# A change to a kernel

A Trainium2 kernel in Tile for eight cores. Each change is traced through the code before it is run; then its result is given, and at the end why.

## The inputs

From the reference program:

~~~python
kernel_name = 'mk_recurrent_d1_jaxref_r8_50cd53'
~~~

The reference program's inputs, by name, type and shape, before any split over the cores:

~~~text
L0_attn_hidden_states: bfloat16 [8, 512, 128]
L0_attn_Wq: bfloat16 [256, 128]
L0_attn_bq: bfloat16 [256]
L0_attn_Wk: bfloat16 [256, 128]
L0_attn_bk: bfloat16 [256]
L0_attn_Wv: bfloat16 [256, 128]
L0_attn_bv: bfloat16 [256]
L0_attn_Wo: bfloat16 [128, 256]
L0_attn_bo: bfloat16 [128]
L0_ffn_wq: bfloat16 [128, 128]
L0_ffn_wk: bfloat16 [128, 128]
L0_ffn_wv: bfloat16 [128, 128]
L0_ffn_wp: bfloat16 [128, 128]
L0_ffn_wo: bfloat16 [128, 128]
L0_ffn_ln1_g: bfloat16 [128]
L0_ffn_ln1_b: bfloat16 [128]
L0_ffn_ln2_g: bfloat16 [128]
L0_ffn_ln2_b: bfloat16 [128]
L0_ffn_sel_w: bfloat16 [128, 32]
L0_ffn_keys: bfloat16 [32, 128, 128]
L0_ffn_values: bfloat16 [32, 128, 128]
~~~

## The kernel

This version passes the check below. Lines that stand in the diff are not repeated here, as marked.

~~~python
import numpy as np
import concourse.bass as bass
import concourse.tile as tile
from concourse import mybir
F32 = mybir.dt.float32
F16 = mybir.dt.float16
BF16 = mybir.dt.bfloat16
ALU = mybir.AluOpType
AF = mybir.ActivationFunctionType
AX = mybir.AxisListType
S, D, H, E = 512, 128, 16, 32
NF = 59
NKEEP = 54
R_Q = 2 * NF
R_M = R_Q + 8
SHIFT = 70.0
R_OK = 1e33
def input_shard_spec():
    return {"L0_attn_hidden_states": (("core_a", "core_b", "hbm"), None, None)}
def _tables():
    f = 1.0 / 10000.0 ** (np.arange(0, D, 2, dtype=np.float64) / D)
    low = f[NKEEP:]
    n = NF - NKEEP
    lo2, hi2 = low[-1] ** 2, low[0] ** 2
    th = np.cos((2 * np.arange(n) + 1) * np.pi / (2 * n))
    nodes2 = (lo2 + hi2) / 2 + (hi2 - lo2) / 2 * th
    nodes = np.sqrt(nodes2)
    L = np.ones((n, len(low)))
    for a in range(n):
        for c in range(n):
            if c != a:
                L[a] *= (low**2 - nodes2[c]) / (nodes2[a] - nodes2[c])
    fr = np.concatenate([f[:NKEEP], nodes])
    csin = np.zeros((NF, 64))
    ccos = np.zeros((NF, 64))
    csin[:NKEEP, :NKEEP] = ccos[:NKEEP, :NKEEP] = np.eye(NKEEP)
    ccos[NKEEP:, NKEEP:] = L
    csin[NKEEP:, NKEEP:] = L * low[None, :] / nodes[:, None]
    mg = np.zeros((128, 2, 128))
    mg[:64, 0, :NF] = csin.T
    mg[64:, 0, NF:R_Q] = ccos.T
    mg[64:, 1, :NF] = ccos.T
    mg[:64, 1, NF:R_Q] = -csin.T
    ident_q = np.zeros((128, 2, 128))
    for g in range(4):
        for d in range(8):
            ident_q[32 * g + d, 0, R_Q + d] = 1.0
    tok = (4 * np.arange(128)[None, :] + np.arange(4)[:, None]).reshape(-1)
    ang = fr[:, None] * tok[None, :]
    phi = np.zeros((128, S))
    phi[:NF], phi[NF:R_Q] = np.sin(ang), np.cos(ang)
    phi[R_M] = 1.0
    rc = np.zeros((128, S))
    rs = np.zeros((128, S))
    rc[:NF] = rc[NF:R_Q] = np.cos(ang)
    rs[:NF] = rs[NF:R_Q] = np.sin(ang)
    rc[R_Q : R_Q + 8] = 1.0
    rot = np.concatenate([np.stack([rc[:, 256 * h : 256 * h + 256], rs[:, 256 * h : 256 * h + 256]], 1) for h in (0, 1)], 1)
    return mg, ident_q, phi, rot
def kernel(tc, ins, outs):
    nc = tc.nc
    out = outs[0]
    mg, ident_q, phi, rot_np = _tables()
    mgf = mg.reshape(128, 256)
    mg_hi = mgf.astype(np.float16)
    mg_lo = (mgf - mg_hi.astype(np.float64)).astype(np.float16)
    c_16 = nc.inline_tensor(
        np.concatenate([np.eye(128), mg_hi, mg_lo, ident_q.reshape(128, 256)], axis=1).astype(np.float16), name="c_16"
    )
    c_id32 = nc.inline_tensor(np.eye(128).astype(np.float32), name="c_id32")
    c_rot = nc.inline_tensor(rot_np.astype(np.float32).reshape(128, 1024), name="c_rot")
    c_phi = nc.inline_tensor(phi.astype(np.float16), name="c_phi")
    A = lambda n: ins["L0_attn_" + n]
    W = lambda n: ins["L0_ffn_" + n]
    v, s, g, t = nc.vector, nc.scalar, nc.gpsimd, nc.tensor
    sc8 = float(1.0 / np.sqrt(8.0))
    sc128 = float(1.0 / np.sqrt(128.0))
    with (
# ... lines 79 to 87 stand in the diff
        nc.sync.dma_start(out=x[:], in_=A("hidden_states").rearrange("o (p f) d -> p (o f) d", f=4))
        wraw = {n: cp.tile([128, 128], BF16, name="raw_" + n) for n in ("wq", "wk", "wp", "wv", "wo")}
        s.dma_start(out=wraw["wp"][:], in_=W("wp")[:, :])
        c16 = cp.tile([128, 896], F16, name="c16")
        s.dma_start(out=c16[:], in_=c_16[:, :])
        id16 = c16[:, 0:128]
        for n in ("wk", "wq"):
            s.dma_start(out=wraw[n][:], in_=W(n)[:, :])
        vecs = cp.tile([128, 4], BF16, name="vecs")
        ld = nc.sync.dma_start
        for k, n in enumerate(("ln1_g", "ln1_b")):
            ld(out=vecs[:, k : k + 1], in_=W(n).rearrange("(p o) -> p o", o=1))
        id32t = cp.tile([128, 128], F32, name="id32")
        id32 = id32t[:]
        ld(out=id32, in_=c_id32[:, :])
        kst = [cp.tile([128, 4, S], F16, name=f"kst{q}") for q in range(4)]
        aw = cp.tile([128, 3, 2, 128], BF16, name="aw")
        for k, n in enumerate(("Wq", "Wk")):
            ld(out=aw[:, k], in_=A(n).rearrange("(h p) d -> p h d", h=2))
        abq = cp.tile([128, 2, 2], BF16, name="abq")
        ld(out=abq[:, 0, :], in_=A("bq").rearrange("(h p) -> p h", h=2))
        ld(out=kst[0][:], in_=c_phi[:, :].unsqueeze(1).to_broadcast([128, 4, S]))
        rot = cp.tile([128, 2, 2, 256], F32, name="rot")
        rv = c_rot[:, :].rearrange("p (h a b) -> p h a b", h=2, a=2)
        ld(out=rot[:, 0], in_=rv[:, 0])
        ld(out=wraw["wv"][:], in_=W("wv")[:, :])
        ld(out=aw[:, 2], in_=A("Wv").rearrange("(h p) d -> p h d", h=2))
        awo = cp.tile([128, 2, 128], BF16, name="awo")
        ld(out=awo[:], in_=A("Wo").rearrange("d (h e) -> d h e", h=2))
# ... lines 117 to 135 stand in the diff
            v.bn_stats(st6[:, b, :], x[:, b, :])
        for b in range(4):
            v.bn_aggr(mv[:, b, :], st6[:, b, :])
        r12 = cp.tile([128, 2, 4], F32, name="r12")
        s.activation(r12[:, 1, :], mv[:, :, 1], AF.Ln, bias=epst[:, 1:2], scale=1.0 + 1e-5)
# ... lines 141 to 258 stand in the diff
            v.reciprocal(rc_[:], sm)
            v.tensor_mul(
                acc[:, 2 * hf : 2 * hf + 2, 4 * q : 4 * q + 4, :], pv[:, :, :, 0:8],
                rc_[:].unsqueeze(3).to_broadcast([128, 2, 4, 8]),
            )
        def unsafe(hf):
            mx = wk.tile([128, 1], F32, name="mx")
            v.tensor_reduce(mx[:], sums[:, hf].rearrange("p q k -> p (q k)"), axis=AX.X, op=ALU.max)
            ps = psa.tile([1, 128], F32, name="mx_ps", tag="a")
            mc_ = wk.tile([128, 1], F32, name="mc_")
            v.tensor_scalar(mc_[:], mx[:], R_OK, None, op0=ALU.is_ge)
            t.transpose(ps[:], mc_[:], id32)
            fl = cp.tile([1, 1], mybir.dt.int32, name=f"fl{hf}")
            v.tensor_reduce(fl[:], ps[:], axis=AX.X, op=ALU.max)
            return fl
        def exact_if(hf, fl):
            flag = nc.values_load(fl[0:1, 0:1], min_val=0, max_val=1, skip_runtime_bounds_check_because="is_ge gives 0 or 1")
# ... lines 276 to 319 stand in the diff
            for h in range(2):
                t.matmul(ps[:, 128:129], aw[:, 1, h, :], abq[:, 0, h : h + 1], start=h == 0, stop=h == 1)
            mc = cp.tile([128, 128], F16, name="mc")
# ... lines 323 to 339 stand in the diff
            ncw = cp.tile([128, 128], F16, name="ncw")
            s.activation(ncw[:], ps[:], AF.Copy)
            ps = psm.tile([1, 128], F32, name="bo_ps", tag="m")
            for h in range(2):
                t.matmul(ps[:], abq[:, 1, h : h + 1], wot[:, h, :], start=h == 0, stop=False)
# ... lines 345 to 356 stand in the diff
            for c in range(2):
                ps = pst.tile([128, 2, S], F32, name="sc_ps", tag="st")
                for k in range(2):
                    b = 2 * c + k
                    t.matmul(ps[:, k, :], tt[:, 128 * b : 128 * (b + 1)], xnt[:], start=True, stop=True)
                nmc = wk.tile([128, 2], F32, name="nmc")
                v.tensor_reduce(nmc[:], ps[:], axis=AX.X, op=ALU.max, negate=True)
                v.tensor_scalar(nm[:, 2 * c : 2 * c + 2], nmc[:], sc128, None, op0=ALU.mult)
# ... lines 365 to 370 stand in the diff
                for k in range(2):
# ... lines 372 to 382 stand in the diff
        src = cp.tile([128, 4, 128], F32, name="src")
# ... lines 384 to 400 stand in the diff
                v.bn_stats(st2[:, b, :], src[:, 2 * hf + b, :])
            for b in range(2):
                v.bn_aggr(mv2[:, b, :], st2[:, b, :])
# ... lines 404 to 409 stand in the diff
            ps = psa.tile([128, 256], F32, name="z2_ps", tag="a")
# ... lines 411 to 421 stand in the diff
            top = wk.tile([128, 2, 8], F32, name="top")
            for b in range(2):
                v.max(top[:, b, :], lg[:, b, :])
            v.tensor_scalar(ex[:], ex[:], 1.0, None, op0=ALU.add)
            v.reciprocal(ex[:], ex[:])
# ... lines 427 to 432 stand in the diff
            gt = wk.tile([E, 256], F16, name="gt")
            v.tensor_copy(gt[:], gt_ps[:])
            gd = gds[hf]
            nc.sync.dma_start(out=gd[:, :], in_=gt[:])
            for q in range(4):
# ... lines 438 to 465 stand in the diff
            v.tensor_scalar(sg_[:], ff[:], -80.0, None, op0=ALU.max)
            s.activation(sg_[:], sg_[:], AF.Exp, scale=-1.0)
            v.tensor_mul(ff[:], ff[:], sout[:, bs])
            v.tensor_scalar(sg_[:], sg_[:], 1.0, None, op0=ALU.add)
# ... lines 470 to 519 stand in the diff
            for hf in range(2):
                inc = cc.remote_dma_broadcast_einops(every[hf][:], mine[hf][:], remote_sem=cc.sems[hf], repeat="R p f -> S p R f")
                cc.wait_inc(cc.sems[hf], inc, acquire=[every[hf][:]])
                nc.sync.dma_start(
                    out=ov[:, :, 2 * hf : 2 * hf + 2, :].rearrange("p r f d -> p r (f d)"), in_=every[hf][:]
                )
~~~

## The check

Each version is built for the chip and then run in the instruction-level simulator with its race detector on. The run must end, and the outputs must be finite and agree with the reference within bounds. A version can fail by a data race, a semaphore race, a deadlock, NaN or inf, wrong values, a read of memory that it has not written, or a refusal by the build. The simulator fills memory that was never written with NaN and refuses most reads of bytes that still belong to an earlier tile. Tile gives a tile its slot at its first write; tiles of one tag take their slots in the order in which the code first writes them, while other ready work may be reordered; a deadlock over slots is found when the kernel is built.

## Change 1, to the kernel above

~~~diff
--- before.py
+++ after.py
@@ -79,9 +79,11 @@
         tc.sbuf_pool(name="const", bufs=1) as cp,
         tc.sbuf_pool(name="work", bufs=3) as wk,
         tc.sbuf_pool(name="pbuf", bufs=4) as pb,
+        tc.sbuf_pool(name="fallback", bufs=1) as fb,
         tc.psum_pool(name="ps_a", bufs=2) as psa,
         tc.psum_pool(name="ps_st", bufs=2) as pst,
         tc.psum_pool(name="ps_m", bufs=2) as psm,
+        tc.manual_schedule(engines={mybir.EngineType.PE, mybir.EngineType.DVE, mybir.EngineType.Activation, mybir.EngineType.Pool}),
     ):
         s.preload_act_table_set("natural_log_exp_and_others")
         x = cp.tile([128, 4, 128], BF16, name="x")
@@ -117,19 +119,24 @@
         ld(out=abq[:, 1, :], in_=A("bv").rearrange("(h p) -> p h", h=2))
         abo = cp.tile([1, 128], BF16, name="abo")
         ld(out=abo[:], in_=A("bo").rearrange("(o d) -> o d", o=1))
-        wpsp = cp.tile([128, 4, 4, 32], BF16, name="wpsp")
-        v.memset(wpsp[:], 0.0)
-        v.tensor_copy(wpsp[:, :, :, 0:8], wraw["wp"][:].rearrange("p (t g d) -> p t g d", t=4, g=4))
-        wsp = cp.tile([128, 4, 4, 32], F16, name="wsp")
-        g.memset(wsp[:], 0.0)
-        g.tensor_copy(wsp[:, :, :, 0:8], wraw["wq"][:].rearrange("p (t g d) -> p t g d", t=4, g=4))
         epst = cp.tile([128, 2], F32, name="epst")
         v.memset(epst[:, 0:1], 1e-5)
         v.memset(epst[:, 1:2], 1e-10)
+        wpsp = cp.tile([128, 4, 4, 32], BF16, name="wpsp")
+        v.memset(wpsp[:], 0.0)
+        wsp = cp.tile([128, 4, 4, 32], F16, name="wsp")
+        g.memset(wsp[:], 0.0)
         ones = cp.tile([1, 128], BF16, name="ones")
         g.memset(ones[:], 1.0)
         vaug = cp.tile([128, 4, H, 9], F16, name="vaug")
         g.memset(vaug[:], 1.0)
+        w16 = cp.tile([128, 3, 128], F16, name="w16")
+        idb = cp.tile([128, 128], BF16, name="idb")
+        vecf = cp.tile([128, 4], F32, name="vecf")
+        g.tensor_copy(wpsp[:, :, :, 0:8], wraw["wp"][:].rearrange("p (t g d) -> p t g d", t=4, g=4))
+        g.tensor_copy(w16[:, 0, :], wraw["wk"][:])
+        g.tensor_copy(wsp[:, :, :, 0:8], wraw["wq"][:].rearrange("p (t g d) -> p t g d", t=4, g=4))
+        g.tensor_copy(idb[:], id16)
         st6 = wk.tile([128, 4, 6], F32, name="st6")
         mv = cp.tile([128, 4, 2], F32, name="mv")
         for b in range(4):
@@ -141,118 +148,128 @@
         s.activation(r12[:, 0, :], mv[:, :, 1], AF.Ln, bias=epst[:, 0:1])
         s.activation(r12[:], r12[:], AF.Exp, scale=-0.5)
         wg = cp.tile([128, 4, 2, 128], F16, name="wg")
-        for q in range(4):
-            ps = psm.tile([128, 256], F32, name="wg_ps", tag="m")
+        wgp = []
+        def wg_mm(q):
+            ps = (psa if q < 2 else psm).tile([128, 256], F32, name="wg_ps", tag="a" if q < 2 else "m")
             w = wpsp[:, q].rearrange("p g d -> p (g d)")
             t.matmul(ps[:], w, c16[:, 128:384], start=True, stop=False)
             t.matmul(ps[:], w, c16[:, 384:640], start=False, stop=True)
-            v.tensor_add(wg[:, q].rearrange("p a c -> p (a c)"), ps[:], c16[:, 640:896])
+            wgp.append(ps)
+        def wg_add(q):
+            v.tensor_add(wg[:, q].rearrange("p a c -> p (a c)"), wgp[q][:], c16[:, 640:896])
+        wg_mm(0)
+        wg_mm(1)
         z = cp.tile([128, 4, 128], F32, name="z")
-        xn = cp.tile([128, 4, 128], F32, name="xn")
         xn16 = cp.tile([128, 4, 128], F16, name="xn16")
+        nmr = cp.tile([128, 4], F32, name="nmr")
+        zt_ps = psm.tile([128, S], F32, name="zt_ps", tag="m")
         for b in range(4):
             v.tensor_scalar(z[:, b, :], x[:, b, :], mv[:, b, 0:1], r12[:, 1, b : b + 1], op0=ALU.subtract, op1=ALU.mult)
-        vecf = cp.tile([128, 4], F32, name="vecf")
+            t.transpose(zt_ps[:, 128 * b : 128 * (b + 1)], z[:, b, :], id32)
         v.tensor_copy(vecf[:, 0:2], vecs[:, 0:2])
-        zt_ps = psa.tile([128, S], F32, name="zt_ps", tag="a")
-        for b in range(4):
-            t.transpose(zt_ps[:, 128 * b : 128 * (b + 1)], z[:, b, :], id32)
+        v.scalar_tensor_tensor(nmr[:], mv[:, :, 0], -1.0, r12[:, 0, :], op0=ALU.mult, op1=ALU.mult)
         x1h = cp.tile([128, S], F16, name="x1h")
         x1f = cp.tile([128, S], F32, name="x1f")
         x1l = cp.tile([128, S], F16, name="x1l")
+        wg_add(0)
         s.activation(x1h[:], zt_ps[:], AF.Identity, scale=vecf[:, 0:1], bias=vecf[:, 1:2])
         v.tensor_scalar(x1f[:], zt_ps[:], vecf[:, 0:1], vecf[:, 1:2], op0=ALU.mult, op1=ALU.add)
         v.tensor_sub(x1l[:], x1f[:], x1h[:])
-        nmr = cp.tile([128, 4], F32, name="nmr")
-        v.scalar_tensor_tensor(nmr[:], mv[:, :, 0], -1.0, r12[:, 0, :], op0=ALU.mult, op1=ALU.mult)
+        wg_add(1)
         for b in range(4):
             s.activation(xn16[:, b, :], x[:, b, :], AF.Identity, scale=r12[:, 0, b : b + 1], bias=nmr[:, b : b + 1])
-        w16 = cp.tile([128, 3, 128], F16, name="w16")
-        g.tensor_copy(w16[:, 0, :], wraw["wk"][:])
-        g.tensor_copy(w16[:, 1, :], wraw["wv"][:])
-        kt_ps = psm.tile([128, S], F32, name="kt_ps", tag="m")
-        t.matmul(kt_ps[:], w16[:, 0, :], x1h[:], start=True, stop=False)
-        t.matmul(kt_ps[:], w16[:, 0, :], x1l[:], start=False, stop=True)
         kt = cp.tile([128, S], F16, name="kt")
-        s.activation(kt[:], kt_ps[:], AF.Copy)
+        qt = [cp.tile([128, S], F16, name=f"qt{q}") for q in range(4)]
+        selw = cp.tile([128, E], BF16, name="selw")
+        sel16 = cp.tile([128, E], F16, name="sel16")
         def k_rows(q):
             for j in range(4):
                 h = 4 * q + j
                 ld(out=kst[q][R_Q : R_Q + 8, j, :], in_=kt[8 * h : 8 * h + 8, :])
-        def load_rest():
-            for q in range(1, 4):
-                ld(out=kst[q][:], in_=c_phi[:, :].unsqueeze(1).to_broadcast([128, 4, S]))
-                k_rows(q)
-            ld(out=rot[:, 1], in_=rv[:, 1])
-            for k, n in enumerate(("ln2_g", "ln2_b")):
-                ld(out=vecs[:, 2 + k : 3 + k], in_=W(n).rearrange("(p o) -> p o", o=1))
-            ld(out=selw[:], in_=W("sel_w")[:, :])
-            ld(out=wraw["wo"][:], in_=W("wo")[:, :])
-            v.tensor_copy(vecf[:, 2:4], vecs[:, 2:4])
-            g.tensor_copy(w16[:, 2, :], wraw["wo"][:])
-            g.tensor_copy(sel16[:], selw[:])
-        selw = cp.tile([128, E], BF16, name="selw")
-        sel16 = cp.tile([128, E], F16, name="sel16")
-        k_rows(0)
-        qt = [cp.tile([128, S], F16, name=f"qt{q}") for q in range(4)]
-        for q in range(4):
+        def q_proj(q, eng):
             ps = psm.tile([128, S], F32, name="q_ps", tag="m")
             w = wsp[:, q].rearrange("p g d -> p (g d)")
             t.matmul(ps[:], w, x1h[:], start=True, stop=False)
             t.matmul(ps[:], w, x1l[:], start=False, stop=True)
-            s.activation(qt[q][:], ps[:], AF.Copy)
-        v_ps = psm.tile([128, 4, 128], F32, name="v_ps", tag="m")
-        for b in range(4):
-            t.matmul(v_ps[:, b, :], x1h[:, 128 * b : 128 * (b + 1)], w16[:, 1, :], start=True, stop=True)
-        s.activation(vaug[:, :, :, 0:8], v_ps[:].rearrange("p b (h d) -> p b h d", d=8), AF.Copy)
+            if eng is s:
+                s.activation(qt[q][:], ps[:], AF.Copy)
+            else:
+                v.tensor_copy(qt[q][:], ps[:])
+        kt_ps = psa.tile([128, S], F32, name="kt_ps", tag="a")
+        t.matmul(kt_ps[:], w16[:, 0, :], x1h[:], start=True, stop=False)
+        t.matmul(kt_ps[:], w16[:, 0, :], x1l[:], start=False, stop=True)
+        q_proj(0, v)
+        s.activation(kt[:], kt_ps[:], AF.Copy)
+        k_rows(0)
+        for q in range(1, 4):
+            ld(out=kst[q][:], in_=c_phi[:, :].unsqueeze(1).to_broadcast([128, 4, S]))
+            k_rows(q)
+        ld(out=rot[:, 1], in_=rv[:, 1])
+        for k, n in enumerate(("ln2_g", "ln2_b")):
+            ld(out=vecs[:, 2 + k : 3 + k], in_=W(n).rearrange("(p o) -> p o", o=1))
+        ld(out=selw[:], in_=W("sel_w")[:, :])
+        ld(out=wraw["wo"][:], in_=W("wo")[:, :])
         acc = cp.tile([128, 4, H, 8], F16, name="acc")
         sums = cp.tile([128, 2, 4, 8], F32, name="sums")
         U = [cp.tile([128, 2, 4, 256], F16, name=f"U{q}") for q in range(4)]
-        def build_u(hf, q):
+        xn = cp.tile([128, 4, 128], F32, name="xn")
+        unit = lambda n: (n // 16, n % 16 // 4, n % 4)
+        ST, PT, NEGM, PV = {}, {}, {}, {}
+        def build_u(n):
+            hf, q, j = unit(n)
             cols = slice(256 * hf, 256 * hf + 256)
-            for j in range(4):
-                rows = slice(32 * j, 32 * j + 8)
-                gp = psa.tile([128, 2, 256], F32, name="g_ps", tag="a")
-                t.matmul(gp[:, 0, :], wg[rows, q, 0, :], qt[q][rows, cols], start=True, stop=True)
-                t.matmul(gp[:, 1, :], wg[rows, q, 1, :], qt[q][rows, cols], start=True, stop=True)
-                cs = wk.tile([128, 2, 256], F32, name="cs")
-                v.tensor_mul(cs[:], gp[:], rot[:, hf])
-                g.tensor_add(U[q][:, hf, j, :], cs[:, 0, :], cs[:, 1, :])
-        def sample_max(hf, q):
-            negm = wk.tile([128, 2, 2, 2], F32, name="negm")
-            for jj in range(2):
-                ps = psa.tile([128, 4, 128], F32, name="ss_ps", tag="a")
-                for k in range(4):
-                    j, b = 2 * jj + k // 2, k % 2
-                    t.matmul(
-                        ps[:, k, :], U[q][0:R_M, hf, j, 128 * b : 128 * (b + 1)], kst[q][0:R_M, j, 0:128],
-                        start=True, stop=True,
-                    )
-                v.tensor_reduce(negm[:, jj].rearrange("p a b -> p (a b)"), ps[:], axis=AX.X, op=ALU.max, negate=True)
+            rows = slice(32 * j, 32 * j + 8)
+            gp = psa.tile([128, 2, 256], F32, name="g_ps", tag="a")
+            t.matmul(gp[:, 0, :], wg[rows, q, 0, :], qt[q][rows, cols], start=True, stop=True)
+            t.matmul(gp[:, 1, :], wg[rows, q, 1, :], qt[q][rows, cols], start=True, stop=True)
+            cs = wk.tile([128, 2, 256], F32, name="cs")
+            v.tensor_mul(cs[:], gp[:], rot[:, hf])
+            g.tensor_add(U[q][:, hf, j, :], cs[:, 0, :], cs[:, 1, :])
+        def sample(n):
+            hf, q, j1 = unit(n)
+            jj = j1 // 2
+            if jj == 0:
+                NEGM[n // 4] = wk.tile([128, 2, 2, 2], F32, name="negm")
+            negm = NEGM[n // 4]
+            ps = psa.tile([128, 4, 128], F32, name="ss_ps", tag="a")
+            for k in range(4):
+                j, b = 2 * jj + k // 2, k % 2
+                t.matmul(
+                    ps[:, k, :], U[q][0:R_M, hf, j, 128 * b : 128 * (b + 1)], kst[q][0:R_M, j, 0:128],
+                    start=True, stop=True,
+                )
+            v.tensor_reduce(negm[:, jj].rearrange("p a b -> p (a b)"), ps[:], axis=AX.X, op=ALU.max, negate=True)
+        def max_row(n):
+            hf, q, _ = unit(n)
             ps = psa.tile([8, 128], F32, name="mt_ps", tag="a")
-            t.transpose(ps[:], negm[:].rearrange("p c a b -> p (c a b)"), id32)
+            t.transpose(ps[:], NEGM[n // 4][:].rearrange("p c a b -> p (c a b)"), id32)
             mt = wk.tile([8, 128], F16, name="mt")
             v.tensor_scalar(mt[:], ps[:], -SHIFT / sc8, None, op0=ALU.add)
-            nc.sync.dma_start(
-                out=U[q][R_M : R_M + 1, hf].rearrange("o h (b p) -> o (h b) p", b=2), in_=mt[:]
-            )
-        def attend(hf, q):
-            pv = psm.tile([128, 2, 4, 9], F32, name="pv", tag="m")
-            for j in range(4):
-                ps = pst.tile([128, 4, 256], F32, name="st_ps", tag="st")
+            ld(out=U[q][R_M : R_M + 1, hf].rearrange("o h (b p) -> o (h b) p", b=2), in_=mt[:])
+        def scores(n):
+            hf, q, j = unit(n)
+            ps = pst.tile([128, 4, 256], F32, name="st_ps", tag="st")
+            for jb in range(4):
+                t.matmul(
+                    ps[:, jb, :], kst[q][0 : R_M + 1, j, 128 * jb : 128 * (jb + 1)], U[q][0 : R_M + 1, hf, j, :],
+                    start=True, stop=True,
+                )
+            PT[n] = pb.tile([128, 4, 256], BF16, name="pt")
+            s.activation(PT[n][:], ps[:], AF.Exp, scale=sc8)
+        def values(n):
+            hf, q, j = unit(n)
+            if j == 0:
+                PV[n // 4] = psm.tile([128, 2, 4, 9], F32, name="pv", tag="m")
+            pv = PV[n // 4]
+            for b in range(2):
                 for jb in range(4):
                     t.matmul(
-                        ps[:, jb, :], kst[q][0 : R_M + 1, j, 128 * jb : 128 * (jb + 1)], U[q][0 : R_M + 1, hf, j, :],
-                        start=True, stop=True,
+                        pv[:, b, j, :], PT[n][:, jb, 128 * b : 128 * (b + 1)], vaug[:, jb, 4 * q + j, :],
+                        start=jb == 0, stop=jb == 3,
                     )
-                pt = pb.tile([128, 4, 256], BF16, name="pt")
-                s.activation(pt[:], ps[:], AF.Exp, scale=sc8)
-                for b in range(2):
-                    for jb in range(4):
-                        t.matmul(
-                            pv[:, b, j, :], pt[:, jb, 128 * b : 128 * (b + 1)], vaug[:, jb, 4 * q + j, :],
-                            start=jb == 0, stop=jb == 3,
-                        )
+        def normalize(n):
+            hf, q, _ = unit(n)
+            pv = PV[n // 4]
             sm = sums[:, hf, q, :].rearrange("p (b h) -> p b h", b=2)
             v.tensor_copy(sm, pv[:, :, :, 8])
             rc_ = wk.tile([128, 2, 4], F32, name="rc")
@@ -276,44 +293,48 @@
             with tc.If(flag > 0):
                 for q in range(4):
                     with tc.For_i(0, 4, 1) as j:
-                        uh = wk.tile([128, 256], F16, name="uh")
-                        kh = wk.tile([128, S], F16, name="kh")
-                        vh = wk.tile([128, 4, 9], F16, name="vh")
+                        uh = fb.tile([128, 256], F16, name="uh")
+                        kh = fb.tile([128, S], F16, name="kh")
+                        vh = fb.tile([128, 4, 9], F16, name="vh")
                         v.tensor_copy(uh[0:R_M], U[q][0:R_M, hf, bass.ds(j, 1), :].rearrange("p o i -> p (o i)"))
                         v.tensor_copy(kh[:], kst[q][:, bass.ds(j, 1), :].rearrange("p o i -> p (o i)"))
                         v.tensor_copy(vh[:], vaug[:, :, bass.ds(4 * q + j, 1), :].rearrange("p b o d -> p b (o d)"))
-                        negm = wk.tile([128, 2], F32, name="negx")
+                        negm = fb.tile([128, 2], F32, name="negx")
                         for b in range(2):
                             ps = psa.tile([128, S], F32, name="sx_ps", tag="a")
                             t.matmul(ps[:], uh[0:R_M, 128 * b : 128 * (b + 1)], kh[0:R_M, :], start=True, stop=True)
                             v.tensor_reduce(negm[:, b : b + 1], ps[:], axis=AX.X, op=ALU.max, negate=True)
                         ps = psa.tile([2, 128], F32, name="mx2_ps", tag="a")
                         t.transpose(ps[:], negm[:], id32)
-                        mt = wk.tile([2, 128], F16, name="mtx")
+                        mt = fb.tile([2, 128], F16, name="mtx")
                         v.tensor_copy(mt[:], ps[:])
                         nc.sync.dma_start(out=uh[R_M : R_M + 1, :].rearrange("o (b p) -> o b p", b=2), in_=mt[:])
-                        ps = pst.tile([128, 4, 256], F32, name="stx_ps", tag="st")
-                        for jb in range(4):
-                            t.matmul(ps[:, jb, :], kh[0 : R_M + 1, 128 * jb : 128 * (jb + 1)], uh[0 : R_M + 1, :], start=True, stop=True)
-                        pt = pb.tile([128, 4, 256], BF16, name="ptx", tag="pt")
-                        s.activation(pt[:], ps[:], AF.Exp, scale=sc8)
-                        pv = psm.tile([128, 2, 9], F32, name="pvx", tag="m")
+                        pt = fb.tile([128, 4, 256], BF16, name="ptx")
+                        for c in range(2):
+                            ps = psa.tile([128, 2, 256], F32, name="stx_ps", tag="a")
+                            for k in range(2):
+                                jb = 2 * c + k
+                                t.matmul(ps[:, k, :], kh[0 : R_M + 1, 128 * jb : 128 * (jb + 1)], uh[0 : R_M + 1, :], start=True, stop=True)
+                            s.activation(pt[:, 2 * c : 2 * c + 2, :], ps[:], AF.Exp, scale=sc8)
+                        pv = psa.tile([128, 2, 9], F32, name="pvx", tag="a")
                         for b in range(2):
                             for jb in range(4):
                                 t.matmul(pv[:, b, :], pt[:, jb, 128 * b : 128 * (b + 1)], vh[:, jb, :], start=jb == 0, stop=jb == 3)
-                        rc_ = wk.tile([128, 2, 1], F32, name="rcx")
+                        rc_ = fb.tile([128, 2, 1], F32, name="rcx")
                         v.reciprocal(rc_[:], pv[:, :, 8:9])
-                        ah = wk.tile([128, 2, 8], F16, name="ah")
+                        ah = fb.tile([128, 2, 8], F16, name="ah")
                         v.tensor_mul(ah[:], pv[:, :, 0:8], rc_[:].to_broadcast([128, 2, 8]))
                         v.tensor_copy(acc[:, 2 * hf : 2 * hf + 2, bass.ds(4 * q + j, 1), :].rearrange("p b o d -> p b (o d)"), ah[:])
-                project(hf)
+                for _ in project(hf, fb):
+                    pass
         sout = cp.tile([128, 4, 128], F32, name="sout")
         def complex_attention():
-            xt_ps = psa.tile([128, S], F16, name="xt_ps", tag="a")
+            xt_ps = psm.tile([128, S], F16, name="xt_ps", tag="m")
             for b in range(4):
                 t.transpose(xt_ps[:, 128 * b : 128 * (b + 1)], xn16[:, b, :], id16)
             xnt = cp.tile([128, S], F16, name="xnt")
             s.activation(xnt[:], xt_ps[:], AF.Copy)
+            yield
             ps = psm.tile([128, 132], F32, name="mc_ps", tag="m")
             for h in range(2):
                 t.matmul(ps[:, 0:128], aw[:, 0, h, :], aw[:, 1, h, :], start=h == 0, stop=h == 1)
@@ -323,17 +344,18 @@
             s.activation(mc[:], ps[:, 0:128], AF.Copy)
             cb = cp.tile([128, 1], F32, name="cb")
             s.activation(cb[:], ps[:, 128:129], AF.Copy)
+            yield
             ps = psm.tile([128, S], F32, name="tt_ps", tag="m")
             t.matmul(ps[:], mc[:], xnt[:], start=True, stop=True)
             tt = cp.tile([128, S], F16, name="tt")
             s.activation(tt[:], ps[:], AF.Identity, bias=cb[:, 0:1])
-            idb = cp.tile([128, 128], BF16, name="idb")
-            g.tensor_copy(idb[:], id16)
+            yield
             ps = psm.tile([128, 2, 128], BF16, name="wot_ps", tag="m")
             for h in range(2):
                 t.transpose(ps[:, h, :], awo[:, h, :], idb[:])
             wot = cp.tile([128, 2, 128], BF16, name="wot")
             s.activation(wot[:], ps[:], AF.Copy)
+            yield
             ps = psm.tile([128, 128], F32, name="nc_ps", tag="m")
             for h in range(2):
                 t.matmul(ps[:], aw[:, 2, h, :], wot[:, h, :], start=h == 0, stop=h == 1)
@@ -345,12 +367,14 @@
             t.matmul(ps[:], ones[0:1, 0:1], abo[:], start=False, stop=True)
             bor = cp.tile([1, 128], F16, name="bor")
             s.activation(bor[:], ps[:], AF.Copy)
+            yield
             ps = psm.tile([128, 4, 128], F32, name="vo_ps", tag="m")
             for b in range(4):
                 t.matmul(ps[:, b, :], xnt[:, 128 * b : 128 * (b + 1)], ncw[:], start=True, stop=False)
                 t.matmul(ps[:, b, :], ones[:], bor[:], start=False, stop=True)
             vo = cp.tile([128, 4, 128], F16, name="vo")
             s.activation(vo[:], ps[:], AF.Copy)
+            yield
             nm = cp.tile([128, 4], F32, name="nm")
             csum = cp.tile([128, 4], F32, name="csum")
             pc = cp.tile([128, 4, S], BF16, name="pc")
@@ -365,6 +389,7 @@
                 for k in range(2):
                     b = 2 * c + k
                     s.activation(pc[:, b, :], ps[:, k, :], AF.Exp, scale=sc128, bias=nm[:, b : b + 1], accum_out=csum[:, b : b + 1])
+                yield
             pct = cp.tile([128, 4, S], BF16, name="pct")
             for jj in range(2):
                 ps = psm.tile([128, 2, S], BF16, name="pct_ps", tag="m")
@@ -372,11 +397,13 @@
                     for b in range(4):
                         jb = 2 * jj + k
                         t.transpose(ps[:, k, 128 * b : 128 * (b + 1)], pc[:, b, 128 * jb : 128 * (jb + 1)], idb[:])
-                v.tensor_copy(pct[:, 2 * jj : 2 * jj + 2, :], ps[:])
+                (s.copy if jj else v.tensor_copy)(pct[:, 2 * jj : 2 * jj + 2, :], ps[:])
+                yield
             ps = psm.tile([128, 4, 128], F32, name="so_ps", tag="m")
             for b in range(4):
                 for jb in range(4):
                     t.matmul(ps[:, b, :], pct[:, jb, 128 * b : 128 * (b + 1)], vo[:, jb, :], start=jb == 0, stop=jb == 3)
+            yield
             rs_ = cp.tile([128, 4], F32, name="rs_")
             v.reciprocal(rs_[:], csum[:])
             v.tensor_mul(sout[:], ps[:], rs_[:].unsqueeze(2).to_broadcast([128, 4, 128]))
@@ -384,17 +411,19 @@
         gbc = [cp.tile([128, E, 256], F16, name=f"gbc{hf}") for hf in range(2)]
         x2 = [cp.tile([128, 256], F16, name=f"x2_{hf}") for hf in range(2)]
         gds = [nc.dram_tensor(f"gd{hf}", [E, 256], F16, kind="Internal") for hf in range(2)]
-        def project(hf):
+        def project(hf, wk=wk):
             bs = slice(2 * hf, 2 * hf + 2)
             ps = psa.tile([128, 256], F16, name="at_ps", tag="a")
             for b in range(2):
                 t.transpose(ps[:, 128 * b : 128 * (b + 1)], acc[:, 2 * hf + b].rearrange("p h d -> p (h d)"), id16)
             at = wk.tile([128, 256], F16, name="at")
             v.tensor_copy(at[:], ps[:])
+            yield
             ps = psa.tile([128, 2, 128], F32, name="wo_ps", tag="a")
             for b in range(2):
                 t.matmul(ps[:, b, :], at[:, 128 * b : 128 * (b + 1)], w16[:, 2, :], start=True, stop=True)
             v.tensor_add(src[:, bs], ps[:], xn[:, bs])
+            yield
             st2 = wk.tile([128, 2, 6], F32, name="st2")
             mv2 = wk.tile([128, 2, 2], F32, name="mv2")
             for b in range(2):
@@ -404,6 +433,7 @@
             r3 = wk.tile([128, 2], F32, name="r3")
             s.activation(r3[:], mv2[:, :, 1], AF.Ln, bias=epst[:, 0:1])
             s.activation(r3[:], r3[:], AF.Exp, scale=-0.5)
+            yield
             z2 = wk.tile([128, 2, 128], F32, name="z2")
             for b in range(2):
                 v.tensor_scalar(z2[:, b, :], src[:, 2 * hf + b, :], mv2[:, b, 0:1], r3[:, b : b + 1], op0=ALU.subtract, op1=ALU.mult)
@@ -411,11 +441,13 @@
             for b in range(2):
                 t.transpose(ps[:, 128 * b : 128 * (b + 1)], z2[:, b, :], id32)
             v.tensor_scalar(x2[hf][:], ps[:], vecf[:, 2:3], vecf[:, 3:4], op0=ALU.mult, op1=ALU.add)
+            yield
             lg_ps = psa.tile([128, 2, E], F32, name="lg_ps", tag="a")
             for b in range(2):
                 t.matmul(lg_ps[:, b, :], x2[hf][:, 128 * b : 128 * (b + 1)], sel16[:], start=True, stop=True)
             lg = wk.tile([128, 2, E], F32, name="lg")
             v.tensor_copy(lg[:], lg_ps[:])
+            yield
             ex = wk.tile([128, 2, E], F32, name="ex")
             v.tensor_scalar(ex[:], lg[:], -80.0, None, op0=ALU.max)
             s.activation(ex[:], ex[:], AF.Exp, scale=-1.0)
@@ -427,6 +459,7 @@
             gate = wk.tile([128, 2, E], F16, name="gate")
             for b in range(2):
                 v.scalar_tensor_tensor(gate[:, b, :], lg[:, b, :], top[:, b, 3:4], ex[:, b, :], op0=ALU.is_ge, op1=ALU.mult)
+            yield
             gt_ps = psa.tile([E, 256], F16, name="gt_ps", tag="a")
             for b in range(2):
                 t.transpose(gt_ps[:, 128 * b : 128 * (b + 1)], gate[:, b, :], id16)
@@ -438,28 +471,43 @@
                 sl = slice(8 * q, 8 * q + 8)
                 nc.sync.dma_start(out=gbc[hf][:, sl, :], in_=gd[sl, :].unsqueeze(0).to_broadcast([128, 8, 256]))
         mine = [cp.tile([128, 256], BF16, name=f"mine{hf}") for hf in range(2)]
-        def experts(hf, kinds):
-            bs = slice(2 * hf, 2 * hf + 2)
+        keys = cp.tile([128, E, 128], BF16, name="keys")
+        vals = cp.tile([128, E, 128], BF16, name="vals")
+        def load_experts():
+            for q in range(8):
+                sl = slice(4 * q, 4 * q + 4)
+                ld(out=keys[:, sl, :], in_=W("keys")[sl].rearrange("e d h -> d e h"))
+                ld(out=vals[:, sl, :], in_=W("values")[sl].rearrange("e h d -> h e d"))
+        def experts(hf, kinds, pool, tag):
+            per = E // len(kinds)
             y_ps = psm.tile([128, 2, 128], F32, name="y_ps", tag="m")
-            for e4 in range(E // 4):
-                ps = pst.tile([128, 4, 256], F32, name="h_ps", tag="st")
-                hg = pb.tile([128, 4, 256], F16, name="hg")
-                gb = gbc[hf][:, 4 * e4 : 4 * e4 + 4, :]
-                for k in range(4):
-                    t.matmul(ps[:, k, :], keys[:, 4 * e4 + k, :], x2[hf][:], start=True, stop=True)
-                if kinds[e4] == "D":
-                    v.scalar_tensor_tensor(hg[:], ps[:], 0.0, gb, op0=ALU.max, op1=ALU.mult)
-                else:
-                    hr = pb.tile([128, 4, 256], F16, name="hr")
-                    s.activation(hr[:], ps[:], AF.Relu)
-                    (v if kinds[e4] == "A" else g).tensor_mul(hg[:], hr[:], gb)
-                for k in range(4):
-                    e = 4 * e4 + k
+            late = None
+            def second(i, hg):
+                for k in range(per):
+                    e = per * i + k
                     for b in range(2):
                         t.matmul(
                             y_ps[:, b, :], hg[:, k, 128 * b : 128 * (b + 1)], vals[:, e, :],
                             start=(e == 0 and b == 0), stop=(e == E - 1), skip_group_check=True,
                         )
+            for i, kind in enumerate(kinds):
+                ps = pool.tile([128, per, 256], F32, name="h_ps", tag=tag)
+                hg = pb.tile([128, per, 256], F16, name="hg")
+                gb = gbc[hf][:, per * i : per * i + per, :]
+                for k in range(per):
+                    t.matmul(ps[:, k, :], keys[:, per * i + k, :], x2[hf][:], start=True, stop=True)
+                if kind == "D":
+                    v.scalar_tensor_tensor(hg[:], ps[:], 0.0, gb, op0=ALU.max, op1=ALU.mult)
+                else:
+                    hr = pb.tile([128, per, 256], F16, name="hr")
+                    s.activation(hr[:], ps[:], AF.Relu)
+                    (v if kind == "A" else g).tensor_mul(hg[:], hr[:], gb)
+                if late:
+                    second(*late)
+                late = (i, hg)
+                yield
+            second(*late)
+            bs = slice(2 * hf, 2 * hf + 2)
             ff = wk.tile([128, 2, 128], F32, name="ff")
             v.tensor_add(ff[:], y_ps[:], src[:, bs])
             sg_ = wk.tile([128, 2, 128], F32, name="sg_")
@@ -470,50 +518,78 @@
             v.reciprocal(sg_[:], sg_[:])
             v.tensor_mul(ff[:], ff[:], sg_[:])
             v.tensor_add(mine[hf][:].rearrange("p (f d) -> p f d", f=2), ff[:], x[:, bs])
-        def load_experts():
-            for q in range(4):
-                sl = slice(8 * q, 8 * q + 8)
-                ld(out=keys[:, sl, :], in_=W("keys")[sl].rearrange("e d h -> d e h"))
-                ld(out=vals[:, sl, :], in_=W("values")[sl].rearrange("e h d -> h e d"))
-        keys = cp.tile([128, E, 128], BF16, name="keys")
-        vals = cp.tile([128, E, 128], BF16, name="vals")
-        build_u(0, 0)
-        sample_max(0, 0)
-        load_rest()
-        build_u(0, 1)
-        sample_max(0, 1)
-        attend(0, 0)
-        complex_attention()
-        build_u(0, 2)
-        sample_max(0, 2)
-        attend(0, 1)
-        for b in range(4):
-            g.tensor_scalar(xn[:, b, :], x[:, b, :], mv[:, b, 0:1], r12[:, 0, b : b + 1], op0=ALU.subtract, op1=ALU.mult)
-        load_experts()
-        build_u(0, 3)
-        sample_max(0, 3)
-        attend(0, 2)
-        build_u(1, 0)
-        sample_max(1, 0)
-        attend(0, 3)
-        fl0 = unsafe(0)
-        build_u(1, 1)
-        sample_max(1, 1)
-        attend(1, 0)
-        project(0)
-        build_u(1, 2)
-        sample_max(1, 2)
-        attend(1, 1)
-        exact_if(0, fl0)
-        build_u(1, 3)
-        sample_max(1, 3)
-        attend(1, 2)
-        attend(1, 3)
-        fl1 = unsafe(1)
-        project(1)
-        experts(0, "DDDADADA")
-        exact_if(1, fl1)
-        experts(1, "DAPDADAP")
+            yield
+        done = object()
+        step = lambda it: next(it, done)
+        def drain(it):
+            while step(it) is not done:
+                pass
+        cx = complex_attention()
+        LEAD = 11
+        pj0, pj1 = project(0), project(1)
+        ex0 = None
+        fl = [None, None]
+        for n in range(-LEAD, 34):
+            if n == -8:
+                wg_mm(2)
+                wg_add(2)
+                q_proj(1, s)
+            if n == -7:
+                wg_mm(3)
+                wg_add(3)
+                g.tensor_copy(w16[:, 1, :], wraw["wv"][:])
+            if n == -5:
+                q_proj(2, s)
+            if n == -4:
+                v_ps = psm.tile([128, 4, 128], F32, name="v_ps", tag="m")
+                for b in range(4):
+                    t.matmul(v_ps[:, b, :], x1h[:, 128 * b : 128 * (b + 1)], w16[:, 1, :], start=True, stop=True)
+                s.activation(vaug[:, :, :, 0:8], v_ps[:].rearrange("p b (h d) -> p b h d", d=8), AF.Copy)
+            if n == -2:
+                q_proj(3, s)
+            if 0 <= n < 32:
+                scores(n)
+            if n + LEAD < 32:
+                build_u(n + LEAD)
+            m = n + LEAD - 3
+            if 0 <= m < 32 and m % 2 == 1:
+                sample(m)
+            m = n + LEAD - 4
+            if 0 <= m < 32 and m % 4 == 3:
+                max_row(m)
+            if n < 4:
+                step(cx)
+                if n in (-10, -9):
+                    step(cx)
+            if n == 1:
+                drain(cx)
+                for b in range(4):
+                    g.tensor_scalar(xn[:, b, :], x[:, b, :], mv[:, b, 0:1], r12[:, 0, b : b + 1], op0=ALU.subtract, op1=ALU.mult)
+                v.tensor_copy(vecf[:, 2:4], vecs[:, 2:4])
+                g.tensor_copy(w16[:, 2, :], wraw["wo"][:])
+                g.tensor_copy(sel16[:], selw[:])
+                load_experts()
+            if 1 <= n < 33:
+                values(n - 1)
+                if n % 4 == 0:
+                    normalize(n - 1)
+            if n == 17:
+                fl[0] = unsafe(0)
+            if 18 <= n < 25:
+                step(pj0)
+            if n == 25:
+                drain(pj0)
+                exact_if(0, fl[0])
+                ex0 = experts(0, "DDDADADADADADADA", psa, "a")
+            if n >= 29:
+                step(ex0)
+        fl[1] = unsafe(1)
+        while step(pj1) is not done:
+            step(ex0)
+            step(ex0)
+        drain(ex0)
+        exact_if(1, fl[1])
+        drain(experts(1, "DAPDADAP", pst, "st"))
         every = [cp.tile([128, 8, 256], BF16, name=f"every{hf}") for hf in range(2)]
         ov = out.rearrange("r (p f) d -> p r f d", p=128)
         with tc.collective(replica_groups=[list(range(8))], shared_outs=[every[0][:], every[1][:]], sems=2) as cc:
~~~

### Trace

1. Hunks in order.
- Pools: `fb` (SBUF, bufs=1) is added, and `manual_schedule` over PE, DVE, Activation and Pool.
- Setup: the Pool copies into `wpsp`, `w16[:,0]`, `wsp` and `idb` move early; `epst` memsets move up.
- Projection: `wg_mm`/`wg_add` split over tags "a" and "m"; `zt_ps` goes to "m", `kt_ps` to "a"; `q_proj` may evacuate on DVE; `load_rest` is inlined.
- Attention: split per unit n (0..31) into `build_u`, `sample`, `max_row`, `scores`, `values`, `normalize`, with dicts `NEGM`, `PT`, `PV`.
- `exact_if`: tiles move to `fb`, PSUM to tag "a" only; it runs `project(hf, fb)`.
- `complex_attention` and `project` become generators; one `pct` copy moves to ACT.
- `experts`: generator with pool and tag arguments and delayed second matmuls; `load_experts` uses eight slices.
- Driver: loop n = -11..33, then the tail.

2. PSUM space. `psa` is 2 tiles of at most 2 KiB, `pst` 2 tiles of 4 KiB (`[128,4,256]` F32), `psm` 2 of at most 2 KiB: 2 + 4 + 2 = 8 banks, the number the Trainium skill's PSUM page gives. New tenants: `zt_ps` 2 KiB, `kt_ps` 2 KiB, `stx_ps` `[128,2,256]` F32 2 KiB, `h_ps` with per=2 2 KiB. All fit one bank. In SBUF, `fb` holds single copies of a few KiB, and several three-slot `wk` tags disappear; growth is small.

3. With four engines held in written order, can a slot wait form a cycle? First the prologue. Tag "a": `wg_ps` 0 and 1 fill both slots. PE then transposes z, which of the four held engines needs only DVE's z. DVE does z, `vecf`, `nmr`, `wg_add(0)`, `x1f`, `x1l`, `wg_add(1)`. `kt_ps` needs slot 0, released by `wg_add(0)`, written earlier. `x1l` needs ACT's `x1h`, which needs `zt_ps` and `vecf`, both earlier. Tag "m": `zt_ps`, then `q_ps` 0. No edge points forward.

4. Tag "m" through the loop. The yields of `cx` come after `xnt`, `mc`/`cb`, `tt`, `wot`, `bor`, `vo`, two score halves, two `pct` halves, and `so_ps`: eleven. Steps: n=-11 one, n=-10 two, n=-9 two, then one each, so n=-3 gives the eleventh. `so_ps` is live across that yield. At n=-2 `q_proj(3, s)` takes the other "m" slot and is evacuated on the spot; then `cx` multiplies into `sout`. Two slots suffice. `pv` is first written at n=1 and read by `normalize(3)` at n=4; the next appears at n=5, so one slot.

5. Does `y_ps` of `experts(0)` collide? `ex0` steps from n=29; its first `second` runs at n=30, when `pv` of units 28..31 is live until `normalize(31)` at n=32. That is two live tiles for two slots; no other "m" tile appears before `ex0` ends. Holds exactly.

6. Rings across yields. `PT[n]` is written by `scores(n)` and read by `values(n)` one trip later: two live, four slots. `hg` has `late` plus the current one: two of four. `NEGM` spans `sample(1)` at n=-7 to `max_row(3)` at n=-4. Every `project` step evacuates its "a" tile before yielding, and so does each expert step.

7. Are producers written before their readers? `build_u(n+11)`: unit 0 at n=-11 uses `wg[0]`, `qt[0]`; unit 4 at n=-7 uses `wg[1]` and `qt[1]` (n=-8); unit 8 at n=-3 uses `wg[2]` (n=-8), `qt[2]` (n=-5); unit 12 at n=1 uses `wg[3]` (n=-7), `qt[3]` (n=-2). `sample(1)` at n=-7 follows units 0 and 1. `max_row(3)` at n=-4 precedes `scores(0)` at n=0; last, `max_row(31)` at n=24 precedes `scores(28)`. `vaug` is filled at n=-4, with `w16[:,1]` copied at n=-7, before `values(0)` at n=1. No read goes ahead of its write.

8. Could row 126 of U be overwritten after the max lands? `g.tensor_add` writes all 128 rows of unit 3 at n=-8, and the DMA comes at n=-4. Overlapping accesses of one tile are ordered by the framework. `sample` reads only 0:126.

9. Late constants: `xn`, `vecf[:,2:4]`, `w16[:,2]`, `sel16` and the expert loads are issued at n=1. `project(0)` starts at n=18, reading all of them. `sout` is written at n=-2, read in the expert tail. `idb` and `ones` precede `cx`. `epst` is set before the Ln.

10. `unsafe(0)` at n=17 reads `sums[:,0]`, whose last group is normalized at n=16. Seven steps at n=18..24 finish `pj0`: six yields plus the end. `exact_if(0)` at n=25 may rewrite `acc[:, 0:2]`, `src`, `x2[0]` and `gbc[0]`. The live tiles around it are a `pv` and `PT` entries, outside tags the branch uses: it takes only `fb` tiles and "a", which has no live tile then. `ex0` starts later, so it sees the final values. `exact_if(1)` follows `drain(ex0)` and precedes `experts(1)`.

11. Expert counts. `ex0` has 16 kinds, per=2, 32 experts; the second matmuls run for i-1 and finish after the loop. `start` only at e=0, b=0 clears the bank; b=1 finds clear bits and overwrites, as the PSUM page of the Trainium skill describes for disjoint columns. n=29..33 gives five steps, the `pj1` loop twelve, seventeen in all: sixteen tiles and the tail. `experts(1)` has 8 kinds, per=4, in 4 KiB "st" tiles. "P" multiplies `hr` and `gb`, both SBUF, so Pool touches no PSUM.

12. Engine legality: `q_proj(0, v)` and `s.copy` read PSUM and write SBUF, legal for DVE and ACT. `g.tensor_copy` for `wpsp` is SBUF only, after `v.memset`, same tile. `stx_ps` keeps jb = 2c + k, so `pt` is filled for all four blocks.

13. Weighing. No step leaves a fault. The riskiest new use is tag "m" from n=30 to n=32, where `pv` and `y_ps` fill both slots; it closes on `normalize(n - 1)` at n=32 and on the absence of any third "m" request. The remaining doubt is how the builder treats a branch inside the manually ordered region, which the printed lines do not settle. The forecast is that it passes.

Verdict before the run: it passes the check (chance of passing: 82 in 100).

### Result

The version passed the check.

## Why change 1 passed

A near version deadlocked:

~~~text
concourse.bass_interp.DeadlockException: Deadlock detected!
Tile ptx_1280 (needed by I-1244, BassTileConditionalBlock from kernel.py::292) is waiting for a slot of tag 'pt' of pool 'pbuf' (bufs=4); only 1 of that tag's slots is held (by pt_1226), but this control-flow block can't start until as many are free as its body uses.
If the tiles on a line above must be live at the same time, raise bufs= for their tag or give some of them another tag.
Core 0, ins I-1501, InstMatmult from kernel.py::252 deadlocked waiting for instruction I-1378, InstMatmult from kernel.py::313 to start in instruction I-1501
[cut]
~~~

From that version to this one (the hunks that bear on the fault; 2 others are left out):

~~~diff
--- before.py
+++ after.py
@@ -80,4 +80,5 @@
         tc.sbuf_pool(name="work", bufs=3) as wk,
         tc.sbuf_pool(name="pbuf", bufs=4) as pb,
+        tc.sbuf_pool(name="fallback", bufs=1) as fb,
         tc.psum_pool(name="ps_a", bufs=2) as psa,
         tc.psum_pool(name="ps_st", bufs=2) as pst,
@@ -306,22 +307,24 @@
                         ps = psa.tile([2, 128], F32, name="mx2_ps", tag="a")
                         t.transpose(ps[:], negm[:], id32)
-                        mt = wk.tile([2, 128], F16, name="mtx")
+                        mt = fb.tile([2, 128], F16, name="mtx")
                         v.tensor_copy(mt[:], ps[:])
                         nc.sync.dma_start(out=uh[R_M : R_M + 1, :].rearrange("o (b p) -> o b p", b=2), in_=mt[:])
-                        ps = pst.tile([128, 4, 256], F32, name="stx_ps", tag="st")
-                        for jb in range(4):
-                            t.matmul(ps[:, jb, :], kh[0 : R_M + 1, 128 * jb : 128 * (jb + 1)], uh[0 : R_M + 1, :], start=True, stop=True)
-                        pt = pb.tile([128, 4, 256], BF16, name="ptx", tag="pt")
-                        s.activation(pt[:], ps[:], AF.Exp, scale=sc8)
-                        pv = psm.tile([128, 2, 9], F32, name="pvx", tag="m")
+                        pt = fb.tile([128, 4, 256], BF16, name="ptx")
+                        for c in range(2):
+                            ps = psa.tile([128, 2, 256], F32, name="stx_ps", tag="a")
+                            for k in range(2):
+                                jb = 2 * c + k
+                                t.matmul(ps[:, k, :], kh[0 : R_M + 1, 128 * jb : 128 * (jb + 1)], uh[0 : R_M + 1, :], start=True, stop=True)
+                            s.activation(pt[:, 2 * c : 2 * c + 2, :], ps[:], AF.Exp, scale=sc8)
+                        pv = psa.tile([128, 2, 9], F32, name="pvx", tag="a")
                         for b in range(2):
                             for jb in range(4):
                                 t.matmul(pv[:, b, :], pt[:, jb, 128 * b : 128 * (b + 1)], vh[:, jb, :], start=jb == 0, stop=jb == 3)
-                        rc_ = wk.tile([128, 2, 1], F32, name="rcx")
+                        rc_ = fb.tile([128, 2, 1], F32, name="rcx")
                         v.reciprocal(rc_[:], pv[:, :, 8:9])
-                        ah = wk.tile([128, 2, 8], F16, name="ah")
+                        ah = fb.tile([128, 2, 8], F16, name="ah")
                         v.tensor_mul(ah[:], pv[:, :, 0:8], rc_[:].to_broadcast([128, 2, 8]))
                         v.tensor_copy(acc[:, 2 * hf : 2 * hf + 2, bass.ds(4 * q + j, 1), :].rearrange("p b o d -> p b (o d)"), ah[:])
-                for _ in project(hf):
+                for _ in project(hf, fb):
                     pass
         sout = cp.tile([128, 4, 128], F32, name="sout")
~~~

The place most easily broken is `exact_if(0, fl[0])` at n=25, between `scores(25)` and `values(25)`. `PT[25]` is written before the block, but PE reads it only after, at n=26. One `pv` (units 24 to 27) is also live.

The near message gives the rule: a control-flow block "can't start until as many are free as its body uses". There `ptx` shared tag `pt` of pool `pbuf` (bufs=4). The Python loop over q puts four `ptx` tiles in the body. One slot was held by `pt_1226`, likely unit 25's tile, so three were free. The block waited for a slot whose reader came after the block in the written PE order. The message also shows matmul I-1501 (line 252) waiting for matmul I-1378 (line 313) to start; by the hunk's line numbers, line 313 is the `stx_ps` matmul inside the block.

Here `ptx` comes from `fb`, while `stx_ps` and `pvx` use `psa`, tag "a". No `fb` tile is live outside the block. Tag "a" is empty too: `build_u` ended at n=20, `sample` at n=23, `max_row` at n=24, and `drain(pj0)` precedes the block. `ex0` is only created afterwards. At the second block, `drain(ex0)` has run first. Whether `stx_ps` or `pvx` alone, left in the old tags, would also deadlock was not run.

On a chip. No chip run of this version is shown, and a pass in the simulator leaves that open.

The trace in hindsight. The forecast was right. Step 10 decided it: the branch "takes only `fb` tiles and "a", which has no live tile then". It did not state the rule that the slots for the tiles first written in the whole body must be free before the block starts, and step 13 ranked tag "m" as the riskier place.

Step 9 is false in "reading all of them": `project` reads `xn`, `vecf[:, 2:4]`, `w16[:, 2]` and `sel16`, while `keys` and `vals` are read in `experts`. Step 1 is wrong on two of the setup copies: the `wpsp` copy was `v.tensor_copy` and moves from DVE to Pool, and it and the `wsp` copy now come later, after the memsets; only the copies into `w16[:, 0, :]` and `idb` move earlier.

The other counts recompute: eleven yields in `complex_attention`, six in `project`, seventeen steps of `ex0`. The pass settles, for this code, step 13's doubt about a branch inside the manually ordered region.

To carry over. When a conditional block is placed inside a software-pipelined, manually ordered loop, list the tiles live across the block and check, tag by tag, that the slots its whole body needs for tiles first written in it are free without any release written after the block.
